# A change to a kernel

A Trainium2 kernel in raw Bass. Each change is traced through the code before it is run; then its result is given, and at the end why.

## The inputs

From the reference program:

~~~python
kernel_name = 'mk_recurrent_d1_jaxref_r4_9e49bf'
~~~

The reference program's inputs, by name, type and shape:

~~~text
L0_attn_hidden_states: float32 [4, 512, 512]
L0_attn_slope_rate: float32 [16, 1, 1]
L0_attn_w_qkv: float32 [6144, 512]
L0_attn_w_gate: float32 [2048, 512]
L0_attn_w_out: float32 [512, 2048]
L0_attn_norm_w: float32 [2048]
L0_ffn_router_weight: float32 [64, 512]
L0_ffn_router_bias: float32 [64]
L0_ffn_expert_bias: float32 [64, 512]
~~~

## The kernel

This version passes the check below. Parts that the changes do not touch are left out, as marked.

~~~python
from contextlib import ExitStack
import concourse.bass as bass
from concourse import mybir
from concourse.alu_op_type import AluOpType as ALU
F32 = mybir.dt.float32
F32R = mybir.dt.float32r
ACT = mybir.ActivationFunctionType
AX = mybir.AxisListType
P = 128
NBATCH, SEQ, HID = 4, 512, 512
NHEAD, HD = 16, 128
CH = 128
NCH = SEQ // CH
KC = HID // P
# ... lines 15 to 18 left out
TILES = 2 * NCH
LAST = 2 * PAIRS - 1
# ... lines 21 to 23 left out
QK0, QK1, GATE = range(3)
P1, P2, P6, P5, P7, P4, P3 = range(1, 8)
E1, E2, E3, E4, E5, E7 = range(1, 7)
A_C11, A_C22, A_C21, A_C12 = range(1, 5)
def lightning_block(nc: bass.Bass, x, wgrp, wv, wo, consts_d, router_w, expert_b, out):
# ... lines 29 to 32 left out
    with ExitStack() as ctx:
        def sb(name, shape, dt=F32):
            return ctx.enter_context(nc.sbuf_tensor(name, shape, dt))
        def sem(name):
            return ctx.enter_context(nc.semaphore(name))
        def over(name, shape, dt, base):
            return nc.alloc_sbuf_tensor_at(name, shape, dt, offset=base)
        acc = sb("acc", [P, 2, NCH, HID])
        acc_sq = sb("acc_sq", [P, 2 * SEQ])
        xt_base = nc.sbuf_base
        xt_hi = sb("xt_hi", [P, 8, 2, SEQ], F32R)
        xt_lo = sb("xt_lo", [P, 8, 2, SEQ], F32R)
        w_base = nc.sbuf_base
        w_hi = sb("w_hi", [P, 2, 7, 2, HD], F32R)
        w_lo = sb("w_lo", [P, 2, 7, 2, HD], F32R)
# ... lines 48 to 99 left out
        st_ps = [bank("st_ps0"), bank("st_ps1"), bank("st_ps2")]
        v_ps = bank("v_ps")
        out_ps = bank("out_ps")
        tk_ps = bank("tk_ps")
        score_ps = bank("score_ps")
        head_ps = bank("head_ps")
        x0_in = [sem(f"x0_in{c}") for c in range(NCH)]
        x1_in = [sem(f"x1_in{c}") for c in range(NCH)]
        x2_in, x3_in = sem("x2_in"), sem("x3_in")
        const_in, ffn_const_in = sem("const_in"), sem("ffn_const_in")
        w_in, wv_in, wo_in = sem("w_in"), sem("wv_in"), sem("wo_in")
        spilled = [sem("spilled0"), sem("spilled1"), sem("spilled2")]
        block_in = [sem(f"block_in{i}") for i in range(8)]
        res_in = [sem(f"res_in{t}") for t in range(TILES)]
        stored0 = [sem(f"stored0_{t}") for t in range(TILES)]
        stored1 = sem("stored1")
        xt_turned = sem("xt_turned")
        made, prod = sem("made"), sem("prod")
        v_full = sem("v_full")
        turned, scored, kv_full, head_full = sem("turned"), sem("scored"), sem("kv_full"), sem("head_full")
        out_full = sem("out_full")
        top_turned, bias_full, sq_summed = sem("top_turned"), sem("bias_full"), sem("sq_summed")
        xt_h, ln_row_a = sem("xt_h"), sem("ln_row_a")
        cols_exp, decay_exp = sem("cols_exp"), sem("decay_exp")
        w_h, wv_h, wo_h, wo_scaled = sem("w_h"), sem("wv_h"), sem("wo_h"), sem("wo_scaled")
        ffn_const_h = sem("ffn_const_h")
        acted, v_taken, k_row_set = sem("acted"), sem("v_taken"), sem("k_row_set")
        squared, gate_h = sem("squared"), sem("gate_h")
        ln_std, rms_root, rms_scaled = sem("ln_std"), sem("rms_root"), sem("rms_scaled")
        score_taken, score_exp, ffn_silu = sem("score_taken"), sem("score_exp"), sem("ffn_silu")
        stats_in, ln_stat, ln_row = sem("stats_in"), sem("ln_stat"), sem("ln_row")
        xt_l = sem("xt_l")
        cols_made, cols_set = sem("cols_made"), sem("cols_set")
        ffn_const_l = sem("ffn_const_l")
        joined, state_set, probs_set, q_decayed = sem("joined"), sem("state_set"), sem("probs_set"), sem("q_decayed")
# ... lines 135 to 141 stand in the diff
        weighted, summed_p = sem("weighted"), sem("summed_p")
        LN_TILES = (0, NCH, 2 * NCH, 4 * NCH)
        LN_DONE = (0, NCH + 7, 2 * NCH + 14, 4 * NCH + 21)
        RMS_STEPS = 5
        TOP_STEPS = 12
        def unit(ss, h, b):
            return 4 * ss + 2 * h + b
        def group(ss, g):
            return 3 * ss + g
# ... lines 151 to 158 left out
        def filled(bp, f):
            return fill_order.index((bp, f)) + 1
# ... lines 161 to 172 left out
        def fill_bank(bp, f):
            if bp == 0:
                return (out_ps, tk_ps, score_ps, head_ps)[f % 4] if f < 8 else (out_ps, head_ps)[f % 2]
            free = [st_ps[2]] * 3 + [out_ps, head_ps, st_ps[2], out_ps, head_ps, st_ps[2], out_ps, v_ps]
            return (free + [st_ps[2], out_ps, v_ps, st_ps[2], out_ps])[f]
        def fill_bank_left(bp, f):
            at = fill_order.index((bp, f))
            before = [i for i in fill_order[:at] if fill_bank(*i) is fill_bank(bp, f)]
            return before[-1] if before else None
# ... lines 182 to 188 stand in the diff
                return acc[:, b, c, :]
            return late_row[:, c, :] if b else gated[:, c // 2, c % 2, :]
        def stage(f):
            if f % 3 < 2:
                return gate_hi[:, f % 3, :], gate_lo[:, f % 3, :]
            return stage_hi[:, :], stage_lo[:, :]
        def bias_bank(t):
            return v_ps if t else st_ps[2]
        def value_bank(ss, f):
            if has_router(ss) and f % 2:
                return st_ps[1]
            return tk_ps if ss == 0 and f == 1 else v_ps
# ... lines 201 to 207 left out
        tail_row = [over(f"tail_row{i}", [P, HID], F32, xt_base + i // 2 % 2 * 32768 + (T1 + i // 4) * 4096 + i % 2 * 2048)[:, :]
                    for i in range(TILES)]
        FINAL = 3 * LAST + GATE
        tail_gate_hi, tail_gate_lo = xt_hi[:, T2, :, :], xt_lo[:, T2, :, :]
        tail_square = k_t[:, 0, :]
        block = ctx.enter_context(nc.Block())
        @block.sync
        def _(sp):
            def load_group(pair, n, g):
                sp.wait_ge(w_l, 2 * n)
# ... lines 218 to 227 left out
            def spill(f):
                hi, lo = stage(f)
                sp.wait_ge(xt_l, filled(1, f))
                sp.dma_start(spill_hi[f], hi.bitcast(F32)).then_inc(spilled[f % 3], 16)
                sp.dma_start(spill_lo[f], lo.bitcast(F32)).then_inc(spilled[f % 3], 16)
            def load_block(blk):
                for k in range(2):
                    sp.dma_start(xt_hi[:, blk, k, :].bitcast(F32), spill_hi[2 * blk + k]).then_inc(block_in[blk], 16)
                    sp.dma_start(xt_lo[:, blk, k, :].bitcast(F32), spill_lo[2 * blk + k]).then_inc(block_in[blk], 16)
# ... lines 237 to 242 left out
            for c in range(NCH):
                sp.dma_start(acc[:, 0, c, :], x_t[0][:, c, :]).then_inc(x0_in[c], 16)
# ... lines 245 to 320 left out
            sp.wait_ge(prod, prods(group(ss, GATE)))
            for t in range(TILES):
                if t == 6:
                    sp.wait_ge(w_l, 2 * group(ss + 1, QK0))
                sp.dma_start(tail_res[t], x_t[2 + t // NCH][:, t % NCH, :]).then_inc(res_in[t], 16)
            for t in range(TILES):
                sp.wait_ge(summed_v, t + 1)
                sp.dma_start(out_t[2 + t // NCH][:, t % NCH, :], acc[:, t // NCH, t % NCH, :]).then_inc(stored1, 16)
# ... lines 329 to 332 left out
        def _(pe):
            def fill(bp, f):
                b, k = rows_of(f)
                left = fill_bank_left(bp, f)
                if left is not None:
                    pe.wait_ge(xt_l, filled(*left))
                if fill_bank(bp, f) is v_ps:
                    pe.wait_ge(v_taken, 4)
                if (bp, f) == (1, 0):
                    pe.wait_ge(acted, 3)
                if f // 2 in (T1, T3, T2, T4):
                    pe.wait_ge(t_row, 4 * bp + {T1: 1, T3: 2, T2: 3, T4: 4}[f // 2])
                for c in range(NCH):
                    if f // 2 in (B11, B12) and f % 2 == 0:
                        rows_there(bp, b, c)
                    rows = acc[:, b, c, :] if f >= 8 else row_tile(bp, b, c)
                    last = pe.transpose(fill_bank(bp, f)[:, c * P:(c + 1) * P], rows[:, k * P:(k + 1) * P], ident)
                last.then_inc(xt_turned, 1)
            def rows_there(bp, b, c):
                if bp == 0 and c < 2:
                    pe.wait_ge(ln_row, 2 * b + c + 1)
                elif bp == 0:
                    pe.wait_ge(ln_row_a, 2 * b + c - 1)
                elif b == 0:
# ... lines 357 to 381 stand in the diff
                    x_h2, x_l2 = xt_hi[:, xblk, k, :], xt_lo[:, xblk, k, :]
                    pe.matmul(ps[:, :], w_h2, x_h2, start=first and k == 0, stop=False, skip_group_check=True)
                    pe.matmul(ps[:, :], w_h2, x_l2, start=False, stop=False, skip_group_check=True)
                    end = pe.matmul(ps[:, :], w_l2, x_h2, start=False, stop=last and k == 1, skip_group_check=True)
                end.then_inc(prod, 1)
# ... lines 387 to 389 left out
            def p1(ss, g, buf):
                n = group(ss, g)
                pe.wait_ge(acted, 4 * n if n == 3 else 4 * (n - 1) + A_C21)
                pe.wait_ge(w_l, 2 * n + 1)
                if g == QK0:
# ... lines 395 to 402 left out
            def p6(ss, g, buf):
                n = group(ss, g)
                pe.wait_ge(joined, joins(n) + E1)
                pe.wait_ge(w_l, 2 * n + 2)
# ... lines 407 to 409 left out
            def p5(ss, g, buf):
                n = group(ss, g)
                if n == 3:
                    pe.wait_ge(xt_l, filled(1, 14))
# ... lines 414 to 433 left out
            def v_fill(bp, ss, f):
# ... lines 435 to 454 left out
                for t in tiles:
                    b, c = t // NCH, t % NCH
                    at = 0 if last else (t % 2) * 256
                    for k in range(KC):
                        blk = ((B11, B12), (B21, B22))[k // 2][b]
                        x_h2, x_l2 = (xt[:, blk, k % 2, c * P:(c + 1) * P] for xt in (xt_hi, xt_lo))
                        dst, w_h2, w_l2 = ps[:, at:at + cols], wv_hi[:, k, 0:cols], wv_lo[:, k, 0:cols]
                        pe.matmul(dst, x_h2, w_h2, start=k == 0, stop=False, skip_group_check=True)
                        pe.matmul(dst, x_h2, w_l2, start=False, stop=False, skip_group_check=True)
                        end = pe.matmul(dst, x_l2, w_h2, start=False, stop=k == KC - 1, skip_group_check=True)
# ... lines 465 to 488 left out
            def kv_products(bp, ss, h, b):
                u = unit(ss, h, b)
                pe.wait_ge(k_row_set, 4 * ss + 2 * h + 2)
                if b == 1:
                    pe.wait_ge(state_set, (NCH - 1) * u)
                pe.wait_ge(v_taken, v_before(ss) + (NCH if has_router(ss) else 2) * (b + 1))
                for c in range(NCH - 1):
                    end = pe.matmul(tk_ps[:, c * HD:(c + 1) * HD], k_row[:, b, c, :],
                                    v_row[:, b, c, h * HD:(h + 1) * HD], start=True, stop=True)
                end.then_inc(kv_full, 1)
            def head_output(ss, h, b, ps=head_ps):
                u = unit(ss, h, b)
                pe.wait_ge(probs_set, u + 1)
                pe.wait_ge(q_decayed, u + 1)
                pe.wait_ge(state_set, (NCH - 1) * (u + 1))
                if u == 0:
                    pe.wait_ge(xt_l, filled(1, 7))
                elif u == 4 * LAST + 2:
                    pe.wait_ge(squared, 4 * LAST + 1)
                elif ps is head_ps:
                    pe.wait_ge(squared, u)
                for c in range(NCH):
                    at = slice(c * CH, (c + 1) * CH)
                    last = pe.matmul(ps[:, at], v_row[:, b, c, h * HD:(h + 1) * HD], probs[:, b, c, :],
                                     start=True, stop=c == 0)
                    if c:
                        last = pe.matmul(ps[:, at], state[:, b, c - 1, :], q_t[:, h, b, at], start=False, stop=True)
                last.then_inc(head_full, 1)
# ... lines 517 to 545 left out
            def sum_squares(b, ps, more=None):
                for c in range(NCH):
                    tok = b * SEQ + c * P
                    t = NCH * b + c
                    last = pe.matmul(ps[:, t:t + 1], acc_sq[:, tok:tok + P], ones, start=True, stop=more is None)
                    if more is not None:
                        last = pe.matmul(ps[:, t:t + 1], more[:, c * P:(c + 1) * P], ones, start=False, stop=True)
                last.then_inc(sq_summed, 1)
# ... lines 554 to 564 left out
            def bias1(t):
                if t == 0:
                    pe.wait_ge(top_set, 4)
                elif t == 1:
                    pe.wait_ge(acc_set, TILES * LAST)
                else:
                    pe.wait_ge(ffn_sum, TILES + t - 1)
                bias_product(t, tail_bias[t % 2])
            def step(bp, ss, odd):
                before = ss - 1
# ... lines 575 to 577 left out
                bp0 = 0 if close else bp
# ... lines 579 to 705 left out
            head_output(0, 0, 1)
            fill(1, 15)
            kv_products(0, 0, 1, 0)
            for ss in range(1, 2 * PAIRS):
                step(ss // PAIRS, ss, ss % 2)
            direct_block(4 * FINAL)
            head_output(LAST, 0, 0)
            turn_and_score(LAST, 1, 0)
            bias1(0)
            bias1(1)
            direct_block(4 * FINAL + 1)
            pe.wait_ge(joined, joins(FINAL - 1) + E7)
            head_output(LAST, 0, 1, ps=st_ps[2])
            turn_and_score(LAST, 1, 1)
# ... lines 720 to 747 stand in the diff
            pe.wait_ge(gate_l, 4 * LAST + 4)
            pe.wait_ge(ffn_sum, 2 * TILES)
            last_rows(4)
            last_rows(5)
# ... lines 752 to 755 left out
        def _(act):
            def root_std(part):
                tiles = slice(LN_TILES[part], LN_TILES[part + 1])
# ... lines 759 to 767 left out
            def root_rms(sums, tiles, ps):
                act.wait_ge(sq_summed, sums)
                act.activation(rms[:, 0, tiles], ps[:, tiles], ACT.Sqrt, bias=eps[:, 1:2], scale=1.0 / (NHEAD * HD))
                act.activation(rms[:, 1, tiles], ps[:, tiles], ACT.Identity, bias=eps[:, 1:2],
                               scale=1.0 / (NHEAD * HD)).then_inc(rms_root, 1)
            def take_fill(bp, f):
                act.wait_ge(xt_turned, filled(bp, f))
                if bp == 0:
                    dst = xt_hi[:, f // 2, f % 2, :]
                else:
                    dst = stage(f)[0]
# ... lines 779 to 782 left out
                act.activation(dst, fill_bank(bp, f)[:, :], ACT.Copy).then_inc(xt_h, 1)
            def direct_hi(n, half):
                if half == 0:
                    act.wait_ge(w_in, 16 * (n + 1))
                    if n == 2:
                        act.wait_ge(made, 4)
# ... lines 789 to 793 left out
            def act_direct(j):
                func, scale = func_of(j // 4 % 3)
                act.wait_ge(made, j + 1 if j < 12 else 12 + j % 4 + 1)
# ... lines 797 to 800 left out
                if j == 8:
                    act.wait_ge(t_row, TILES)
                    act.wait_ge(xt_turned, filled(1, 3))
                act.activation(direct(j)[2], direct_bank(j)[:, :], func, scale=scale).then_inc(acted, 1)
# ... lines 805 to 812 left out
            def sums_hi(n, buf):
                act.wait_ge(w_sum, sums(n + 1))
                act.activation(w_hi[:, buf, 3:7, :, :].rearrange("p a k o -> p (a k o)"),
                               land_a[:, :, :, :].rearrange("p a k o -> p (a k o)"), ACT.Copy).then_inc(w_h, 1)
# ... lines 817 to 820 left out
            def out_hi(ss, odd):
                act.wait_ge(wo_in, 16 * (ss + 1))
                act.wait_ge(cols_set, ss + 1)
                for h in range(2):
                    rows = land_b[:, h * HID:(h + 1) * HID]
                    last = act.activation(rows, rows, ACT.Copy, scale=pair_cols[:, odd, NORM + h:NORM + h + 1])
                last.then_inc(wo_scaled, 1)
                act.wait_ge(wo_scaled, ss + 1)
                if ss:
                    act.wait_ge(out_full, TILES * ss)
                else:
                    act.wait_ge(t_row, TILES)
                    act.wait_ge(xt_turned, filled(1, 7))
                act.activation(wo_hi[:, :, :].rearrange("p a f -> p (a f)"), land_b[:, :], ACT.Copy).then_inc(wo_h, 1)
# ... lines 835 to 846 left out
            def act_c11(ss, g):
                func, scale = func_of(g)
                dst = places(g)[0]
                act.wait_ge(joined, joins(group(ss, g)) + E2)
                act.activation(dst, dst, func, scale=scale).then_inc(acted, 1)
            def act_c22(ss, g):
                func, scale = func_of(g)
                dst = places(g)[3]
                act.wait_ge(joined, joins(group(ss, g)) + E5)
                act.activation(dst, dst, func, scale=scale).then_inc(acted, 1)
# ... lines 857 to 864 left out
            def act_c12(ss, g):
                func, scale = func_of(g)
                dst = places(g)[1]
                act.wait_ge(joined, joins(group(ss, g)) + E7)
                act.activation(dst, dst, func, scale=scale).then_inc(acted, 1)
            def take_v(bp, ss, f):
# ... lines 871 to 873 left out
                if ss:
                    act.wait_ge(head_full, 4 * ss - 1 + t // NCH)
# ... lines 876 to 882 left out
            def take_k_rows(ss, odd, h, b):
                u = unit(ss, h, b)
                act.wait_ge(turned, u + 1)
                if u >= 2:
                    act.wait_ge(kv_full, u - 1)
                act.activation(k_row[:, b, :, :].rearrange("p c d -> p (c d)"), tk_ps[:, 0:(NCH - 1) * HD], ACT.Copy,
                               scale=pair_cols[:, odd, KEY + h:KEY + h + 1]).then_inc(k_row_set, 1)
            def take_square(ss, h, b, ps=head_ps):
                u = unit(ss, h, b)
                act.wait_ge(gated_set, u + 1)
                if u:
                    act.wait_ge(sq_added, u)
                act.activation(square[:, :], ps[:, :], ACT.Square).then_inc(squared, 1)
            def tail_gate_high(h):
                act.wait_ge(gated_set, unit(LAST, h, 1) + 1)
                act.wait_ge(prod, prods(FINAL))
                act.activation(tail_gate_hi[:, h, :], gated[:, h, 1, :], ACT.Copy).then_inc(gate_h, 1)
            def gate_high(ss, h, b):
                act.wait_ge(gated_set, unit(ss, h, b) + 1)
# ... lines 902 to 909 left out
            def silu_row(n, row):
                act.wait_ge(ffn_sum, n + 1)
                act.activation(row, row, ACT.Silu, bias=ffn_small[:, 1, n % TILES:n % TILES + 1]).then_inc(ffn_silu, 1)
# ... lines 913 to 916 left out
            def step(bp, ss, odd):
                before = ss - 1
                buf = (odd % 2, (odd + 1) % 2, odd % 2)
                close = ss == PAIRS
                final = ss == LAST
                take_square(before, 0, 1)
                if ss > 1:
                    raw_hi(group(ss, QK1), buf[1])
                decays(ss, odd)
                act.preload_act_table(ACT.Silu)
                act_c11(ss, QK0)
                take_square(before, 1, 0)
                if ss == 1:
                    for i in range(3):
# ... lines 931 to 945 stand in the diff
                    take_k_rows(ss, odd, 0, 1)
                    take_v(bp, ss, 2)
                    take_v(bp, ss, 3)
                    raw_hi(group(ss, GATE), buf[2])
                    for f in range(4, 8):
                        take_v(bp, ss, f)
                else:
                    take_v(bp, ss, 0)
                    take_k_rows(ss, odd, 0, 1)
                    if close:
                        act.preload_act_table(ACT.Sqrt)
                        root_rms(2, slice(0, TILES), st_ps[1])
# ... lines 958 to 1077 left out
            take_square(0, 0, 0)
# ... lines 1079 to 1081 left out
            sums_hi(3, 1)
            take_k_rows(0, 0, 1, 0)
# ... lines 1084 to 1086 left out
            take_k_rows(0, 0, 1, 1)
            take_fill(1, 14)
            act_direct(11)
            take_fill(1, 15)
            for ss in range(1, 2 * PAIRS):
# ... lines 1092 to 1098 stand in the diff
            take_square(LAST, 0, 0)
            gate_high(LAST, 0, 0)
            take_k_rows(LAST, 1, 1, 0)
            silu1(0)
# ... lines 1103 to 1117 stand in the diff
            act_direct(4 * FINAL + 3)
# ... lines 1119 to 1133 stand in the diff
        @block.gpsimd
        def _(pool):
            pool.memset(eps[:, 0:1], LN_EPS).then_inc(eps_set, 1)
            pool.memset(eps[:, 1:2], RMS_EPS).then_inc(eps_set, 1)
            def half_rows(b, half):
                return acc[:, b, :, half * 256:(half + 1) * 256]
            def token_sums0():
                pool.wait_ge(ln_row, NCH)
                pool.wait_ge(ln_row_a, NCH)
                pool.wait_ge(xt_turned, filled(0, 1))
                pool.tensor_tensor(half_rows(0, 0), half_rows(1, 0), half_rows(0, 0), ALU.subtract).then_inc(t_row, 1)
                pool.wait_ge(t_row, 1)
                pool.wait_ge(xt_turned, filled(0, 5))
                pool.tensor_tensor(half_rows(1, 0), half_rows(1, 1), half_rows(1, 0), ALU.subtract).then_inc(t_row, 1)
                pool.wait_ge(t_row, 2)
                pool.wait_ge(xt_turned, filled(0, 7))
# ... lines 1150 to 1152 left out
            def token_sum1(i):
                b11, b21 = (gated[:, :, :, :].rearrange("p a b s -> p (a b) s")[:, :, k * 256:(k + 1) * 256] for k in range(2))
                b12, b22 = (late_row[:, :, k * 256:(k + 1) * 256] for k in range(2))
                dst = half_rows(*((0, 0), (1, 0), (1, 1), (0, 1))[i])
# ... lines 1157 to 1160 left out
                pool.wait_ge(xt_turned, filled(0, 9 + 2 * i))
                pool.wait_ge(t_row, NCH + i)
                pool.tensor_tensor(dst, first, second, ALU.subtract).then_inc(t_row, 1)
            def flat(t):
                return t.rearrange("p a k o -> p (a k o)")
            def direct_lo(n, half):
                blks = slice(2 * half, 2 * half + 2)
                pool.wait_ge(w_h, 2 * n + half + 1)
                pool.tensor_tensor(flat(w_lo[:, n % 2, blks, :, :]), flat(land_a[:, blks, :, :]),
                                   flat(w_hi[:, n % 2, blks, :, :]).bitcast(F32), ALU.subtract).then_inc(w_l, 1)
            def raw_lo(n, buf):
                pool.wait_ge(w_h, 2 * n + 1)
                pool.tensor_tensor(flat(w_lo[:, buf, 0:3, :, :]), flat(land_a[:, 0:3, :, :]),
                                   flat(w_hi[:, buf, 0:3, :, :]).bitcast(F32), ALU.subtract).then_inc(w_l, 1)
            def weight_sums(n):
                a11, a12, a22, a21 = (land_a[:, i, :, :] for i in range(4))
                done = sums(n)
                pool.wait_ge(w_l, 2 * n + 1)
# ... lines 1179 to 1185 left out
            def sums_lo(n, buf):
                pool.wait_ge(w_h, 2 * n + 2)
                pool.tensor_tensor(flat(w_lo[:, buf, 3:7, :, :]), flat(land_a[:, :, :, :]),
                                   flat(w_hi[:, buf, 3:7, :, :]).bitcast(F32), ALU.subtract).then_inc(w_l, 1)
# ... lines 1190 to 1198 left out
            def mask_decay(ss):
                pool.wait_ge(decay_exp, ss + 1)
                for h in range(2):
                    last = pool.tensor_tensor(decay[:, h, 0, :], decay[:, h, 0, :], mask, ALU.mult)
# ... lines 1203 to 1215 left out
            def finish0(t):
                dst = acc[:, t // NCH, t % NCH, :]
                pool.wait_ge(scaled, t + 1)
                pool.tensor_tensor(dst, dst, res_buf(t), ALU.add).then_inc(summed, 1)
            def zero(t):
                pool.wait_ge(stored0[t], 16)
                pool.memset(acc[:, t // NCH, t % NCH, :], 0.0).then_inc(acc_zeroed, 1)
            def weigh(t):
                dst = acc[:, t // NCH, t % NCH, :]
                pool.wait_ge(ffn_silu, TILES + t + 1)
                pool.wait_ge(acc_set, TILES * (LAST - 1) + t + 1)
                pool.tensor_tensor(dst, dst, tail_row[t], ALU.mult).then_inc(weighted, 1)
            def step(bp, ss, odd):
                before = ss - 1
                close = ss == PAIRS
                bp0 = 0 if close else bp
# ... lines 1232 to 1259 left out
                if close:
                    finish0(2)
                    finish0(3)
                    zero(0)
                    zero(1)
                raw_lo(group(ss + 1, QK0), buf[1])
                weight_sums(group(ss + 1, QK0))
                if close:
                    finish0(4)
                    zero(2)
                    finish0(5)
                    zero(3)
                else:
                    add_square(bp, ss, 0, 0)
                sums_lo(group(ss + 1, QK0), buf[1])
                if close:
# ... lines 1276 to 1285 stand in the diff
            direct_lo(0, 1)
            values_lo(0)
            token_sums0()
            direct_lo(1, 0)
# ... lines 1290 to 1302 left out
            for b in range(2):
                pool.memset(acc[:, b, :, :], 0.0).then_inc(acc_zeroed, 1)
            for ss in range(1, 2 * PAIRS):
                step(ss // PAIRS, ss, ss % 2)
            def add_x(t):
                old = acc[:, t // NCH, t % NCH, :]
                pool.wait_ge(rms_scaled, t + 1)
# ... lines 1310 to 1325 stand in the diff
            def inverse_root(dst, root, base, spare, done, at):
                dve.reciprocal(dst, root).then_inc(done, 1)
                dve.wait_ge(done, at + 1)
                dve.tensor_tensor(spare, dst, dst, ALU.mult).then_inc(done, 1)
                dve.wait_ge(done, at + 2)
                dve.tensor_tensor(spare, spare, base, ALU.mult).then_inc(done, 1)
                dve.wait_ge(done, at + 3)
                dve.tensor_scalar(spare, spare, -0.5, 1.5, ALU.mult, ALU.add).then_inc(done, 1)
                dve.wait_ge(done, at + 4)
                dve.tensor_tensor(dst, dst, spare, ALU.mult).then_inc(done, 1)
# ... lines 1336 to 1347 left out
            def row_roots(part):
# ... lines 1349 to 1360 left out
                dve.scalar_tensor_tensor(ln_shift[:, first:stop], mean_var[:, first:stop, 0], -1.0, rstd[:, first:stop],
                                         ALU.mult, ALU.mult).then_inc(ln_stat, 1)
            def normalise(bp, b, c):
                t = NCH * (2 * bp + b) + c
                rows = row_tile(bp, b, c)
                dve.tensor_scalar(rows, rows, mean_var[:, t, 0:1], rstd[:, t:t + 1],
                                  ALU.subtract, ALU.mult).then_inc(ln_row, 1)
            def take_fill(bp, f):
                dve.wait_ge(xt_h, filled(bp, f))
# ... lines 1370 to 1375 left out
                dve.tensor_tensor(lo, fill_bank(bp, f)[:, :], hi.bitcast(F32), ALU.subtract).then_inc(xt_l, 1)
            def take_cols(pair, ss, odd):
# ... lines 1378 to 1380 left out
                dve.tensor_copy(pair_cols[:, odd:odd + 1, :], all_cols[:, bass.ds(pair, 1), :]).then_inc(cols_set, 1)
            def e1(ss, g):
# ... lines 1383 to 1388 left out
                dve.tensor_copy(places(g)[0], st_ps[0][:, :]).then_inc(joined, 1)
            def e2(ss, g):
                n = group(ss, g)
                dst = places(g)[0]
                dve.wait_ge(prod, prods(n) + P2)
                dve.wait_ge(joined, joins(n) + E1)
                dve.tensor_tensor(dst, dst, st_ps[1][:, :], ALU.add).then_inc(joined, 1)
            def e3(ss, g):
                n = group(ss, g)
                dve.wait_ge(prod, prods(n) + P6)
                if g != GATE:
                    dve.wait_ge(head_full, 4 * (ss - 1) + 2 * g + 2)
                dve.tensor_copy(places(g)[1], st_ps[0][:, :]).then_inc(joined, 1)
            def e4(ss, g):
# ... lines 1403 to 1408 left out
                dve.tensor_copy(places(g)[3], st_ps[0][:, :]).then_inc(joined, 1)
            def e5(ss, g):
                n = group(ss, g)
                dst = places(g)[3]
                dve.wait_ge(joined, joins(n) + E4)
                dve.tensor_tensor(dst, dst, st_ps[2][:, :], ALU.add).then_inc(joined, 1)
            def e7(ss, g):
                n = group(ss, g)
                dst = places(g)[1]
                dve.wait_ge(prod, prods(n) + P3)
                dve.tensor_tensor(dst, dst, st_ps[2][:, :], ALU.add).then_inc(joined, 1)
            def score_decay(ss, h, b):
# ... lines 1421 to 1423 left out
                if u >= 2:
                    dve.wait_ge(head_full, u - 1)
                shape = [P, NCH, CH]
                dve.tensor_tensor(probs[:, b, :, :], score_ps[:, :].rearrange("p (c m) -> p c m", c=NCH),
                                  decay[:, h, 0, :].unsqueeze(1).broadcast_to(shape), ALU.mult).then_inc(probs_set, 1)
            def query_decay(ss, h, b):
                late = q_t[:, h, b, CH:SEQ].rearrange("p (c m) -> p c m", m=CH)
                dve.wait_ge(scored, unit(ss, h, b) + 1)
                dve.tensor_tensor(late, late, decay[:, h, 1, :].unsqueeze(1).broadcast_to([P, NCH - 1, CH]),
                                  ALU.mult).then_inc(q_decayed, 1)
            def states(ss, odd, h, b):
                u = unit(ss, h, b)
                dve.wait_ge(kv_full, u + 1)
                if u >= 2:
                    dve.wait_ge(head_full, u - 1)
                at = (NCH - 1) * u
                dve.tensor_copy(state[:, b, 0, :], tk_ps[:, 0:HD]).then_inc(state_set, 1)
                for c in range(1, NCH - 1):
                    dve.wait_ge(state_set, at + c)
                    dve.scalar_tensor_tensor(state[:, b, c, :], state[:, b, c - 1, :],
                                             pair_cols[:, odd, BLOCK + h:BLOCK + h + 1],
# ... lines 1445 to 1452 stand in the diff
                dve.wait_ge(gate_h, 4 * ss + 2 * b + h + 1)
                dve.tensor_tensor(gate_lo[:, h, :], gated[:, h, b, :], gate_hi[:, h, :].bitcast(F32),
                                  ALU.subtract).then_inc(gate_l, 1)
            def add_output(bp, ss, i):
                dve.wait_ge(out_full, TILES * ss + i + 1)
                if i % NCH == 0:
                    dve.wait_ge(acc_zeroed, 2 if bp == 0 else 2 + TILES)
                dst = acc[:, i // NCH, i % NCH, :]
                dve.tensor_tensor(dst, dst, out_ps[:, :], ALU.add).then_inc(acc_set, 1)
            def router_step(bp, part):
# ... lines 1463 to 1465 left out
                half_tiles = slice(TILES * bp, TILES * (bp + 1))
# ... lines 1467 to 1488 left out
                if part == 5:
# ... lines 1490 to 1492 left out
                    dve.tensor_tensor(rest[:, :, :], rest[:, :, :], whole.unsqueeze(2).broadcast_to(shape),
                                      ALU.mult).then_inc(ffn_step, 1)
# ... lines 1495 to 1501 left out
                if part == 7:
                    dve.tensor_tensor(slope, ffn_small[:, 3, :], rstd[:, half_tiles], ALU.mult).then_inc(ffn_step, 1)
                    dve.wait_ge(ffn_step, at + 11)
                    dve.scalar_tensor_tensor(shift, mean_var[:, half_tiles, 0], -1.0, slope, ALU.mult,
                                             ALU.mult).then_inc(ffn_step, 1)
# ... lines 1507 to 1522 left out
            def scale0(t):
                dst = acc[:, t // NCH, t % NCH, :]
                dve.wait_ge(acc_set, TILES * (PAIRS - 1) + t + 1)
                dve.wait_ge(ffn_silu, t + 1)
                dve.scalar_tensor_tensor(dst, dst, rms[:, 2, t:t + 1], ffn_row[:, t % 2, :], ALU.mult,
                                         ALU.mult).then_inc(scaled, 1)
            def sum1(t):
                if t == 0:
                    dve.wait_ge(ffn_step, 2 * TOP_STEPS)
                    dve.wait_ge(prod, prods(FINAL))
                dve.wait_ge(res_in[t], 32)
                sum_ffn(TILES + t, tail_row[t], tail_res[t], tail_bias[t % 2])
            def rms_scale(time, tiles):
                dve.wait_ge(rms_root, time + 1)
                inverse_root(rms[:, 2, tiles], rms[:, 0, tiles], rms[:, 1, tiles], rms[:, 3, tiles], rms_step,
                             RMS_STEPS * time)
                dve.wait_ge(rms_step, RMS_STEPS * (time + 1))
            def step(bp, ss, odd, pair_next):
                before = ss - 1
                close = ss == PAIRS
                last = ss % PAIRS == PAIRS - 1
                final = ss == LAST
                bp0 = 0 if close else bp
                def router(part):
# ... lines 1547 to 1552 stand in the diff
                gate_head(before, 1, 0)
                e4(ss, QK0)
                e5(ss, QK0)
                if ss == 1:
                    gate_low(0, 0, 0)
                gate_low(before, 1, 0)
                gate_head(before, 1, 1)
                e7(ss, QK0)
                score_decay(ss, 0, 0)
                query_decay(ss, 0, 0)
                score_decay(ss, 0, 1)
                query_decay(ss, 0, 1)
                router(3)
                add_output(bp0, before, 0)
# ... lines 1567 to 1584 left out
                if close:
                    scale0(0)
                if last:
                    take_top(bp, 0)
                e3(ss, QK1)
                if close:
                    sum0(2)
                    scale0(1)
                states(ss, odd, 0, 1)
                add_output(bp0, before, 4)
                if last:
                    take_top(bp, 1)
                e4(ss, QK1)
                e5(ss, QK1)
# ... lines 1599 to 1611 stand in the diff
                if close:
                    sum0(5)
                    scale0(4)
                if ss == LAST:
                    return
                take_cols(pair_next, ss + 1, 1 - odd)
                e1(ss, GATE)
                e2(ss, GATE)
                if close:
                    sum0(6)
                    scale0(5)
# ... lines 1623 to 1643 stand in the diff
            normalise(0, 0, 0)
            normalise(0, 0, 1)
            dve.wait_ge(const_in, 16)
            dve.tensor_scalar(all_cols[:, :, NEG:NEG + 2], slopes, -1.0, None, ALU.mult).then_inc(cols_made, 1)
            dve.wait_ge(cols_made, 1)
            dve.tensor_scalar(all_cols[:, :, KEY:KEY + 2], all_cols[:, :, NEG:NEG + 2], tail_pos, None,
                              ALU.mult).then_inc(cols_made, 1)
            dve.tensor_scalar(all_cols[:, :, NORM:NORM + 2], norms, 0.5, None, ALU.mult).then_inc(cols_made, 1)
# ... lines 1652 to 1690 left out
            states(0, 0, 0, 1)
# ... lines 1692 to 1696 left out
            gate_head(0, 0, 0)
# ... lines 1698 to 1700 left out
            take_fill(1, 12)
            query_decay(0, 1, 0)
            take_fill(1, 13)
            score_decay(0, 1, 1)
# ... lines 1705 to 1712 stand in the diff
                dve.wait_ge(gate_h, 4 * LAST + 2 * h + 2)
                dve.tensor_tensor(tail_gate_lo[:, h, :], gated[:, h, 1, :], tail_gate_hi[:, h, :].bitcast(F32),
                                  ALU.subtract).then_inc(gate_l, 1)
            def first_gate_low(h):
# ... lines 1717 to 1722 stand in the diff
                                         ALU.mult, ALU.mult).then_inc(weighed_rows, 1)
            def join_last(t):
                old = acc[:, t // NCH, t % NCH, :]
                dve.wait_ge(weighed_rows, t + 1)
                dve.wait_ge(summed_p, t + 1)
                dve.tensor_tensor(old, old, tail_row[t], ALU.add).then_inc(summed_v, 1)
            gate_head(LAST, 0, 0)
            sum1(0)
            sum1(1)
# ... lines 1732 to 1759 stand in the diff
def kernel(L0_attn_hidden_states, L0_attn_slope_rate, L0_attn_w_qkv, L0_attn_w_gate, L0_attn_w_out,
           L0_attn_norm_w, L0_ffn_router_weight, L0_ffn_router_bias, L0_ffn_expert_bias):
    import numpy as np
    import concourse.bacc as bacc
# ... lines 1764 to 1794 left out
~~~

## The check

Each version is built for the chip and then run in the instruction-level simulator with its race detector on. The run must end, and the outputs must be finite and agree with the reference within bounds. A version can fail by a data race, a semaphore race, a deadlock, NaN or inf, wrong values, a read of memory that it has not written, or a refusal by the build. The simulator fills memory that was never written with NaN and refuses most reads of bytes that still belong to an earlier tile. The race detector takes semaphore waits and drains, with what follows from them, as order. Queue order serves between TensorE's matmuls and transposes, except in the row-tile case below; on another engine it does not order a compute instruction's write after an earlier compute instruction's read, whatever the distance. It also counts as data races, when nothing orders them, two engines on one PSUM bank and 32-partition quadrant, reads included; two matmuls from different row tiles of one tiling mode into one bank and quadrant; and two Pool instructions in which different Q7 cores both read or both write the same 16 partitions, the cores being counted from each operand's start partition. A wait on an engine's compute instruction covers its earlier compute instructions. Most reads of SBUF or PSUM bytes last written under another tensor's name are refused, padding included.

## Change 1, to the kernel above

~~~diff
--- before.py
+++ after.py
@@ -135,7 +135,7 @@
         gated_set, gate_l, acc_set = sem("gated_set"), sem("gate_l"), sem("acc_set")
         ffn_step, top_set, ffn_sum = sem("ffn_step"), sem("top_set"), sem("ffn_sum")
         rms_step, scaled, weighed_rows = sem("rms_step"), sem("scaled"), sem("weighed_rows")
-        joined_rows, summed_v = sem("joined_rows"), sem("summed_v")
+        weighed_v, summed_v = sem("weighed_v"), sem("summed_v")
         eps_set, t_row, acc_zeroed = sem("eps_set"), sem("t_row"), sem("acc_zeroed")
         w_sum, w_l, wv_l, wo_l = sem("w_sum"), sem("w_l"), sem("wv_l"), sem("wo_l")
         decay_set, sq_added, summed = sem("decay_set"), sem("sq_added"), sem("summed")
@@ -182,7 +182,7 @@
         def direct_bank(j):
             return st_ps[j] if j < 3 else st_ps[(j + (j < 12)) % 2]
         def direct(j):
-            row, b = j % 2, j % 4 // 2
+            row, b = (j % 4 // 2, j % 2) if j >= 12 else (j % 2, j % 4 // 2)
             return ((R11, R12), (R21, R22))[row], ((B11, B21), (B12, B22))[b], places(j // 4 % 3)[2 * row + b]
         def row_tile(bp, b, c):
             if bp == 0:
@@ -357,25 +357,29 @@
                     pe.wait_ge(ln_row, NCH + c + 1)
                 else:
                     pe.wait_ge(ln_row_a, NCH + c + 1)
-            def direct_block(j):
+            def direct_block(j, quarters=range(4)):
                 wblks, xblks, _ = direct(j)
                 n, buf, ps = j // 4, j // 4 % 2, direct_bank(j)
-                if n == FINAL:
-                    pe.wait_ge(acted, 4 * (n - 1) + A_C21 if j % 4 < 2 else j - 1)
-                elif j >= 3:
-                    pe.wait_ge(acted, j - 2 if j < 5 else j - 1)
-                if j % 4 < 2:
-                    pe.wait_ge(w_l, 2 * n + j % 2 + 1)
-                if j in (0, 2):
-                    pe.wait_ge(xt_l, filled(0, 3 if j == 0 else 7))
-                for i, (wblk, xblk) in enumerate(zip(wblks, xblks)):
-                    for k in range(2):
-                        w_h2, w_l2 = w_hi[:, buf, wblk, k, :], w_lo[:, buf, wblk, k, :]
-                        x_h2, x_l2 = xt_hi[:, xblk, k, :], xt_lo[:, xblk, k, :]
-                        pe.matmul(ps[:, :], w_h2, x_h2, start=i == 0 and k == 0, stop=False, skip_group_check=True)
-                        pe.matmul(ps[:, :], w_h2, x_l2, start=False, stop=False, skip_group_check=True)
-                        end = pe.matmul(ps[:, :], w_l2, x_h2, start=False, stop=i == 1 and k == 1, skip_group_check=True)
-                end.then_inc(made, 1)
+                if 0 in quarters:
+                    if n == FINAL:
+                        pe.wait_ge(acted, 4 * (n - 1) + A_C21 if j % 4 < 2 else j - 1)
+                    elif j >= 3:
+                        pe.wait_ge(acted, j - 2 if j < 5 else j - 1)
+                    if n == FINAL and j % 2 == 0:
+                        pe.wait_ge(w_l, 2 * n + j % 4 // 2 + 1)
+                    elif n < FINAL and j % 4 < 2:
+                        pe.wait_ge(w_l, 2 * n + j % 2 + 1)
+                    if j in (0, 2):
+                        pe.wait_ge(xt_l, filled(0, 3 if j == 0 else 7))
+                for i in quarters:
+                    wblk, xblk, k = wblks[i // 2], xblks[i // 2], i % 2
+                    w_h2, w_l2 = w_hi[:, buf, wblk, k, :], w_lo[:, buf, wblk, k, :]
+                    x_h2, x_l2 = xt_hi[:, xblk, k, :], xt_lo[:, xblk, k, :]
+                    pe.matmul(ps[:, :], w_h2, x_h2, start=i == 0, stop=False, skip_group_check=True)
+                    pe.matmul(ps[:, :], w_h2, x_l2, start=False, stop=False, skip_group_check=True)
+                    end = pe.matmul(ps[:, :], w_l2, x_h2, start=False, stop=i == 3, skip_group_check=True)
+                if 3 in quarters:
+                    end.then_inc(made, 1)
             def block_product(ps, buf, wblk, xblk, first, last):
                 for k in range(2):
                     w_h2, w_l2 = w_hi[:, buf, wblk, k, :], w_lo[:, buf, wblk, k, :]
@@ -720,28 +724,28 @@
             bias1(2)
             bias1(3)
             kv_products(1, LAST, 1, 0)
-            direct_block(4 * FINAL + 2)
+            direct_block(4 * FINAL + 2, range(3))
+            kv_products(1, LAST, 1, 1)
+            direct_block(4 * FINAL + 2, range(3, 4))
             head_output(LAST, 1, 0)
-            kv_products(1, LAST, 1, 1)
             bias1(4)
             bias1(5)
+            direct_block(4 * FINAL + 3, range(1))
+            head_output(LAST, 1, 1, ps=score_ps)
             pe.wait_ge(squared, 4 * LAST + 3)
-            pe.wait_ge(sq_added, 4 * LAST + 1)
-            pe.wait_ge(state_set, (NCH - 1) * (4 * LAST + 4))
+            pe.wait_ge(sq_added, 4 * LAST + 2)
             sum_squares(0, tk_ps, square)
-            direct_block(4 * FINAL + 3)
+            direct_block(4 * FINAL + 3, range(1, 4))
+            bias1(6)
+            bias1(7)
+            pe.wait_ge(squared, 4 * LAST + 4)
+            sum_squares(1, tk_ps, tail_square)
             pe.wait_ge(gate_l, 4 * LAST + 3)
             pe.wait_ge(wo_l, LAST + 1)
             pe.wait_ge(acted, 4 * FINAL + 3)
             last_rows(0)
-            head_output(LAST, 1, 1, ps=score_ps)
-            bias1(6)
-            bias1(7)
-            pe.wait_ge(gated_set, 4 * LAST + 2)
+            pe.wait_ge(gated_set, 4 * LAST + 3)
             last_rows(1)
-            pe.wait_ge(squared, 4 * LAST + 4)
-            pe.wait_ge(sq_added, 4 * LAST + 2)
-            sum_squares(1, tk_ps, tail_square)
             last_rows(2)
             pe.wait_ge(acted, 4 * FINAL + 4)
             last_rows(3)
@@ -931,15 +935,19 @@
                         act.wait_ge(spilled[i], 32 * (16 // 3 + (i == 0)))
                     gate_high(0, 0, 0)
                 gate_high(before, 1, 0)
-                act_c22(ss, QK0)
                 if ss == 1:
                     raw_hi(group(ss, QK1), buf[1])
-                    out_hi(0, 0)
+                act_c22(ss, QK0)
                 act_c21(ss, QK0)
                 take_square(before, 1, 1)
                 act_c12(ss, QK0)
-                sums_hi(group(ss, QK1), buf[1])
-                take_k_rows(ss, odd, 0, 0)
+                if ss == 1:
+                    out_hi(0, 0)
+                    take_k_rows(ss, odd, 0, 0)
+                    sums_hi(group(ss, QK1), buf[1])
+                else:
+                    sums_hi(group(ss, QK1), buf[1])
+                    take_k_rows(ss, odd, 0, 0)
                 if has_router(ss):
                     take_v(bp, ss, 0)
                     take_v(bp, ss, 1)
@@ -1092,7 +1100,10 @@
                 step(ss // PAIRS, ss, ss % 2)
             def scale_old(t):
                 old = acc[:, t // NCH, t % NCH, :]
-                act.wait_ge(weighted, t + 1)
+                if t < 6:
+                    act.wait_ge(weighted, t + 1)
+                else:
+                    act.wait_ge(weighed_v, t - 5)
                 act.activation(old, old, ACT.Copy, scale=rms[:, 2, t:t + 1]).then_inc(rms_scaled, 1)
             act_direct(4 * FINAL)
             out_hi(LAST, 1)
@@ -1103,15 +1114,17 @@
             silu1(1)
             act_direct(4 * FINAL + 1)
             take_k_rows(LAST, 1, 1, 1)
+            take_square(LAST, 0, 1, ps=st_ps[2])
+            tail_gate_high(0)
             silu1(2)
             silu1(3)
             act_direct(4 * FINAL + 2)
-            take_square(LAST, 0, 1, ps=st_ps[2])
-            tail_gate_high(0)
             take_square(LAST, 1, 0)
             gate_high(LAST, 1, 0)
             silu1(4)
             silu1(5)
+            act.wait_ge(head_full, 4 * LAST + 4)
+            act.activation(tail_square, score_ps[:, :], ACT.Square).then_inc(squared, 1)
             act.preload_act_table(ACT.Sqrt)
             root_rms(3, slice(0, NCH), tk_ps)
             act.preload_act_table(ACT.Silu)
@@ -1119,15 +1132,13 @@
             act.wait_ge(rms_step, 2 * RMS_STEPS)
             scale_old(0)
             scale_old(1)
-            act.wait_ge(gated_set, unit(LAST + 1, 0, 0))
-            act.activation(tail_square, score_ps[:, :], ACT.Square).then_inc(squared, 1)
             tail_gate_high(1)
-            scale_old(2)
-            scale_old(3)
             silu1(6)
             silu1(7)
             act.preload_act_table(ACT.Sqrt)
             root_rms(4, slice(NCH, TILES), tk_ps)
+            scale_old(2)
+            scale_old(3)
             act.wait_ge(rms_step, 3 * RMS_STEPS)
             for t in range(NCH, TILES):
                 scale_old(t)
@@ -1276,10 +1287,10 @@
                     finish0(6)
                     zero(4)
                     finish0(7)
-                    zero(5)
                     add_square(bp, ss, 0, 0)
                 out_lo(ss)
                 if close:
+                    zero(5)
                     zero(6)
                     zero(7)
             direct_lo(0, 0)
@@ -1310,16 +1321,12 @@
                 pool.tensor_tensor(old, old, tail_res[t], ALU.add).then_inc(summed_p, 1)
             out_lo(LAST)
             add_square(1, LAST, 0, 0)
-            for t in range(4):
+            for t in range(2):
                 weigh(t)
             add_square(1, LAST, 0, 1)
-            weigh(4)
-            weigh(5)
-            add_x(0)
-            add_x(1)
-            weigh(6)
-            weigh(7)
-            for t in range(2, TILES):
+            for t in range(2, 6):
+                weigh(t)
+            for t in range(TILES):
                 add_x(t)
         @block.vector
         def _(dve):
@@ -1445,8 +1452,8 @@
                                              tk_ps[:, c * HD:(c + 1) * HD], ALU.mult, ALU.add).then_inc(state_set, 1)
             def gate_head(ss, h, b, ps=head_ps):
                 dve.wait_ge(head_full, unit(ss, h, b) + 1)
-                places_acted = ((1, 3), (2, 4)) if ss in (0, LAST) else ((A_C11, A_C12), (A_C21, A_C22))
-                dve.wait_ge(acted, 4 * group(ss, GATE) + places_acted[h][b])
+                places_acted = ((1, 2), (3, 4)) if ss == LAST else ((A_C11, A_C12), (A_C21, A_C22))
+                dve.wait_ge(acted, 4 * group(ss, GATE) + (((1, 3), (2, 4)) if ss == 0 else places_acted)[h][b])
                 dst = gated[:, h, b, :]
                 dve.scalar_tensor_tensor(dst, dst, 1.0, ps[:, :], ALU.add, ALU.mult).then_inc(gated_set, 1)
             def gate_low(ss, h, b):
@@ -1547,6 +1554,9 @@
                     if has_router(ss if part < 3 else ss - 1):
                         router_step(bp, part)
                 e1(ss, QK0)
+                if ss > 1:
+                    query_decay(before, 1, 1)
+                    gate_head(before, 0, 1)
                 e2(ss, QK0)
                 states(before, 1 - odd, 1, 1)
                 e3(ss, QK0)
@@ -1599,13 +1609,15 @@
                 router(0)
                 if close:
                     sum0(3)
+                add_output(bp0, before, 5)
+                if close:
                     scale0(2)
-                add_output(bp0, before, 5)
                 router(1)
                 if close:
                     sum0(4)
+                add_output(bp0, before, 6)
+                if close:
                     scale0(3)
-                add_output(bp0, before, 6)
                 e7(ss, QK1)
                 router(2)
                 add_output(bp0, before, 7)
@@ -1623,21 +1635,19 @@
                 gate_head(ss, 0, 0)
                 e3(ss, GATE)
                 score_decay(ss, 1, 0)
+                if close:
+                    scale0(6)
                 e4(ss, GATE)
                 e5(ss, GATE)
                 if close:
                     sum0(7)
                 query_decay(ss, 1, 0)
                 gate_low(ss, 0, 0)
+                if close:
+                    scale0(7)
                 score_decay(ss, 1, 1)
-                if close:
-                    scale0(6)
                 states(ss, odd, 1, 0)
-                query_decay(ss, 1, 1)
                 e7(ss, GATE)
-                gate_head(ss, 0, 1)
-                if close:
-                    scale0(7)
             row_stats(0, range(NCH))
             row_roots(0)
             dve.wait_ge(ln_stat, LN_DONE[1])
@@ -1705,8 +1715,8 @@
             take_fill(1, 14)
             query_decay(0, 1, 1)
             gate_head(0, 0, 1)
+            states(0, 0, 1, 0)
             take_fill(1, 15)
-            states(0, 0, 1, 0)
             for ss in range(1, 2 * PAIRS):
                 step(ss // PAIRS, ss, ss % 2, (ss + 1) % PAIRS)
             def tail_gate_low(h):
@@ -1717,6 +1727,10 @@
                 dve.wait_ge(gate_h, 4 * LAST + 2 * h + 1)
                 dve.tensor_tensor(gate_lo[:, h, :], gated[:, h, 0, :], gate_hi[:, h, :].bitcast(F32),
                                   ALU.subtract).then_inc(gate_l, 1)
+            def weigh(t):
+                dst = acc[:, t // NCH, t % NCH, :]
+                dve.wait_ge(ffn_silu, TILES + t + 1)
+                dve.tensor_tensor(dst, dst, tail_row[t], ALU.mult).then_inc(weighed_v, 1)
             def weigh_last(t):
                 dve.wait_ge(out_full, TILES * LAST + t + 1)
                 dve.scalar_tensor_tensor(tail_row[t], tail_out[t][:, :], rms[:, 2, t:t + 1], tail_row[t],
@@ -1732,28 +1746,30 @@
             score_decay(LAST, 1, 0)
             query_decay(LAST, 1, 0)
             first_gate_low(0)
+            gate_head(LAST, 0, 1, ps=st_ps[2])
             score_decay(LAST, 1, 1)
+            states(LAST, 1, 1, 0)
             sum1(2)
             sum1(3)
-            states(LAST, 1, 1, 0)
             query_decay(LAST, 1, 1)
-            gate_head(LAST, 0, 1, ps=st_ps[2])
             states(LAST, 1, 1, 1)
+            tail_gate_low(0)
             gate_head(LAST, 1, 0)
-            tail_gate_low(0)
             sum1(4)
             sum1(5)
             first_gate_low(1)
             rms_scale(1, slice(0, NCH))
-            weigh_last(0)
-            gate_head(LAST, 1, 1, ps=score_ps)
             sum1(6)
             sum1(7)
+            gate_head(LAST, 1, 1, ps=score_ps)
             tail_gate_low(1)
+            weigh(6)
+            weigh(7)
+            weigh_last(0)
             join_last(0)
             weigh_last(1)
+            rms_scale(2, slice(NCH, TILES))
             join_last(1)
-            rms_scale(2, slice(NCH, TILES))
             for t in range(2, TILES):
                 weigh_last(t)
                 join_last(t)
~~~

### Trace

**1. The hunks in order.**
- `joined_rows` becomes `weighed_v`.
- `direct`: for `j >= 12`, row and batch swap places.
- `direct_block` takes `quarters`. The `w_l` waits for FINAL change.
- PE tail: kv, direct, head, bias and `sum_squares` are reordered.
- ACT step: `out_hi(0, 0)`, `raw_hi` and `sums_hi` move.
- ACT tail: `scale_old` waits on two semaphores, and `tail_square` moves ahead of `root_rms(3, ...)`.
- Pool: `zero(5)`, `weigh` and `add_x` are reordered.
- DVE: `gate_head` indices change. `query_decay(1,1)` and `gate_head(0,1)` move to the next step. `scale0` and `states` move. The tail gains `weigh(6)` and `weigh(7)`.

**2. Does the new `direct` numbering agree with its waits?**
With j = 4F, 4F+1, 4F+2, 4F+3 (F = FINAL), (row, b) is (0,0), (0,1), (1,0), (1,1), and the destination is `places[2 * row + b]`. `places_acted = ((1, 2), (3, 4))` indexed by `[h][b]` gives 1, 2, 3, 4, the same order. Row 0 waits for w_l 2n+1 and row 1 for 2n+2, the halves that rows 0 and 1 awaited for n = 0. The numbering is consistent.

**3. Quartered accumulation.**
Block 4F+2 sits in st_ps[0] with `start` at i=0 and `stop` at i=3. `kv_products(1, LAST, 1, 1)` comes between and writes tk_ps, another bank. Block 4F+3 is in st_ps[1], and between its parts come score_ps, tk_ps and nothing in st_ps[1]. The first part awaits `acted` 4F+2, so the reader of 4F+1 has left the bank. `made` rises once per block. No accumulation is disturbed.

**4. `gate_head(before, 0, 1)` in the next DVE step.**
`decays(ss, odd)` on ACT follows `take_square(before, 0, 1)`, which waits for `gated_set`. DVE issues `query_decay(before, 1, 1)` before that gate_head, so its reads of `decay` are covered. The order of increments on `gated_set` and `q_decayed` is unchanged. For ss = 1 the prologue does both, and `step(LAST)` leaves its own pair to the tail. No count is lost.

**5. `states(0, 0, 1, 0)` before `take_fill(1, 15)`.**
It waits for kv_full 3, from `kv_products(0, 0, 1, 0)`, which needs k_row_set 4. ACT issues that fourth `take_k_rows` before its own `take_fill(1, 14)`. PE's `fill(1, 15)` awaits an earlier fill of its bank, not its own. There is no cycle.

**6. `out_hi(0, 0)` moved after `act_c12`, and `scale0(6)`, `scale0(7)` moved earlier.**
The matching Pool part (1232–1259) and the ACT silu places (958–1077) are left out. No cycle can be claimed from the printed lines. For the ring of two `ffn_row` slots, `scale0(2)` still precedes `sum0(4)` and `scale0(3)` precedes `sum0(5)`.

**7. PE tail, liveness and the removed waits (L = LAST).**
`kv_products(1, LAST, 1, 1)` awaits state_set 3(4L+3), so `states(1,0)` has left tk_ps. That call precedes `sum1(2)` on DVE. `bias1(4)` awaits `sum1(2)` and `bias1(5)` awaits `sum1(3)`; both are reachable.
The removed `state_set` wait for 3(4L+4) is also the one inside `head_output(LAST, 1, 1)`, which now comes before `sum_squares(0, ...)`. So `states(1,1)` has finished with tk_ps. The removed wait for sq_added 4L+2 now stands before the first sum. Both removals are covered.

**8. score_ps has two readers.**
ACT's Square reads it after head_full 4L+4, and so does `gate_head(LAST, 1, 1, ps=score_ps)` on DVE. DVE also waits for acted 4F+4, from `act_direct(4 * FINAL + 3)`, which ACT issues after the Square. A wait on an engine's compute instruction covers its earlier compute instructions, so the two reads are ordered.

**9. tk_ps has two sums and one reader between them.**
PE after the change:
`sum_squares(0, tk_ps, square)` writes columns 0–3, and sq_summed becomes 3. Then come `direct_block(4 * FINAL + 3, range(1, 4))`, `bias1(6)`, `bias1(7)`, `pe.wait_ge(squared, 4 * LAST + 4)` and `sum_squares(1, tk_ps, tail_square)`, which writes columns 4–7.
ACT runs `root_rms(3, slice(0, NCH), tk_ps)` in between. It waits for sq_summed 3 and reads tk_ps[:, 0:4] twice. Both accesses span all 128 partitions of one bank.

Is the read ordered before the second write? In the old code the squared 4L+4 increment came from a Square that ACT issued after `root_rms(3, ...)`, so PE's wait covered the read. Now that Square stands before `act.preload_act_table(ACT.Sqrt)` and the root. The wait for squared 4L+4 can pass with both reads still to come.

**10. Other edges that could close it.**
- `direct_block` with quarters 1–3 has no waits, since `0 in quarters` is false.
- `bias1(6)` awaits ffn_sum TILES+5, which is `sum1(4)`. `bias1(7)` awaits TILES+6, which is `sum1(5)`.
- On DVE both precede `rms_scale(1, ...)`, the first DVE wait on this root. The `gate_head(LAST, 1, 0)` before them awaits acted 4F+3, i.e. `act_direct(4 * FINAL + 2)`, which ACT issues before the root.
- The PE waits that come after ACT's root (gate_l 4L+3, acted 4F+4 and so on) stand behind `sum_squares(1, ...)`, and none of the printed ones lies between the two sums.
- The bodies of `bias_product` and `sum_ffn` are left out. Their printed callers carry no `rms_root` wait.

The edge is gone. The Trainium skill's PSUM page states that a TensorE write and a ScalarE access to one bank and quadrant at once collide even at disjoint columns. Different columns are therefore no defence.

**11. Remaining tail.**
`weigh(6)` and `weigh(7)` await ffn_silu TILES+7 and TILES+8, from ACT `silu1(6)` and `silu1(7)`. Those need `sum1(6)` and `sum1(7)`, which DVE issues earlier. `scale_old(6)` and `scale_old(7)` await weighed_v 1 and 2. Pool's `weigh` covers tiles 0–5. After `act_direct(4F+3)`, ACT waits for rms_step 2·5 from `rms_scale(1)`, which needs only the root. DVE then reaches `gate_head(1,1)`, and the tail makes progress. The second `root_rms(4, ...)` awaits sq_summed 4 and is ordered.

**12. Weighing.**
The fault met is the unordered pair in step 9: PE's second `sum_squares` into tk_ps against ACT's `root_rms(3, ...)` read of the same bank. No printed wait orders it on any schedule, and the detector goes by order. The unseen placements of step 6 could hang the kernel earlier, but nothing printed shows that. The forecast is a data race on a PSUM bank.

Verdict before the run: it fails with a data race (chance of passing: 8 in 100).

### Result

The version failed with a data race.

~~~text
PsumBankConflict: PSUM bank conflict (core 0): Activation READ(tk_ps) and the earlier PE WRITE(tk_ps) both use PSUM bank 5, partitions 0-31, and nothing orders them: the earlier instruction is PE instruction #5579 and engine Activation is only synchronized with PE instructions through #5563.
Prior Instruction I-7387 :  PE Matmult out=[dt.float32@tk_ps_set+5:[[512, 128], [1, 1]]] in=[dt.float32@consts_set+513:[[612, 128], [1, 1]], dt.float32@acc_sq_set+640:[[1024, 128], [1, 128]]] start_tensor_calc=True stop_tensor_calc=False tile_size=(128, 128) tile_position=(0, 0) 
Current Instruction I-9322 : ACT Activation wait:S[sq_summed]>=3 out=[dt.float32@rms_set:[[32, 128], [1, 4]]] in=[dt.float32@tk_ps_set:[[512, 128], [1, 4]], dt.float32@eps_set+1:[[2, 128], [1, 1]], 0.00048828125, 0] func=ActivationFunctionType.Sqrt 
~~~

## Trying a fix

Step 9 found it. The PE Matmult into tk_ps_set+5 is `sum_squares(1, tk_ps, tail_square)`; the Activation with sq_summed>=3 is `root_rms(3, ...)`. PE needs that root's completion, `rms_root` 2 (`rms_scale(1, ...)` awaits it), before the second sum.

~~~diff
--- before.py
+++ after.py
@@ -740,4 +740,5 @@
             bias1(7)
             pe.wait_ge(squared, 4 * LAST + 4)
+            pe.wait_ge(rms_root, 2)
             sum_squares(1, tk_ps, tail_square)
             pe.wait_ge(gate_l, 4 * LAST + 3)
~~~

`rms_root` rises at the second of the two root reads, so the wait covers both. The root needs only sq_summed 3 and earlier ACT work, all fed by PE instructions before the new wait, so no cycle appears. The count rests on one earlier root, which `rms_scale` confirms. The remaining risk is a second fault hidden behind the first, in the bodies of `last_rows` or in the moved step lines, whose surroundings are partly left out. Chance of passing: 84 in 100.

The patched version passed the check.

The run confirms that `pe.wait_ge(rms_root, 2)` closes the race and hides no second fault that the check finds; the patched version was not run on a chip. It cures the fault: both root reads now precede the second sum. It gives up the overlap of that sum with the root. The kept `squared` wait becomes redundant, since ScalarE issues that Square before the root. "all fed by PE instructions" is too narrow: `take_square(LAST, 1, 0)` also awaits `sq_added`, which Pool raises.

## Why change 1 failed

Of ScalarE's own instructions, a wait on a ScalarE count covers only those issued up to that increment. In the passing kernel the Square behind `squared` 4·LAST+4 stood after the root, so it protected these reads; the change moved it ahead. The rule is in the check's text. The Trainium skill's PSUM page has a TensorE write against a ScalarE read in one bank and quadrant raise `PSUM_COLLISION`. A chip that overlaps them is harmed.

The trace in hindsight. The forecast of the trace was right, and by the real cause. Step 9 decided it; step 10 searched for another edge.

Step 10 is false in one example: "The PE waits that come after ACT's root (gate_l 4L+3". That count comes from `first_gate_low(1)`, which needs `gate_h` 4L+3 from `gate_high(LAST, 1, 0)`, issued before the root; only `acted` 4F+4 in that pair follows it. The finding stands.

Steps 6 and 10 rested partly on left-out lines. The message and the pass of the patched version settle that no hang came first and that the unseen `bias_product` gave no order. Step 8's order on score_ps holds by the code, and the patched version passed with those lines as the change left them.

To carry over. When an instruction is moved ahead of a PSUM read on its engine's queue, check each wait on the moved instruction's semaphore: it may have covered that read too. Another engine's later access to that bank and quadrant, even in other columns, then needs some other order after the read.
